# Layer-1 attention: score-maximum scratch area and its ordering on the Vector engine

A Trainium2 kernel in raw Bass, reviewed for correctness before it was run.

## The reference

~~~python
import numpy as np
import jax
import jax.numpy as jnp
def _softmax(x, axis=-1):
    return jax.nn.softmax(x, axis=axis)
def _gelu(x):
    return jax.nn.gelu(x, approximate=True)
def _silu(x):
    return jax.nn.silu(x)
def _sigmoid(x):
    return jax.nn.sigmoid(x)
def _layernorm(x, axis=-1, eps=1e-05):
    m = jnp.mean(x, axis=axis, keepdims=True)
    v = jnp.var(x, axis=axis, keepdims=True)
    return (x - m) / jnp.sqrt(v + eps)
def _scatter_add(tgt, idx, src, axis=0):
    return tgt.at[idx].add(src)
def _segment_sum(src, seg, n):
    return jax.ops.segment_sum(src, seg, n)
kernel_name = 'mk_seq_postln_d2_jaxref_r4_dfe70d'
def setup_inputs(seed: int=0):
    np.random.seed(seed)
    _w = jnp.asarray
    def _L0_attn_setup():
        import jax, jax.numpy as jnp
        import numpy as np
        B, L, D = (2, 512, 256)
        H, HD = (16, 64)
        LD = 64
        key = jax.random.key(seed)
        ks = jax.random.split(key, 6)
        s = lambda fan_in: 1.0 / np.sqrt(fan_in)
        x_bld = jax.random.normal(ks[0], (B, L, D), dtype=jnp.float32)
        Wq = jax.random.normal(ks[1], (D, H, HD), dtype=jnp.float32) * s(D)
        Wkv_down = jax.random.normal(ks[2], (D, LD), dtype=jnp.float32) * s(D)
        Wk_up = jax.random.normal(ks[3], (LD, H, HD), dtype=jnp.float32) * s(LD)
        Wv_up = jax.random.normal(ks[4], (LD, H, HD), dtype=jnp.float32) * s(LD)
        Wout = jax.random.normal(ks[5], (H, HD, D), dtype=jnp.float32) * s(H * HD)
        return {'x_bld': x_bld, 'Wq': Wq, 'Wkv_down': Wkv_down, 'Wk_up': Wk_up, 'Wv_up': Wv_up, 'Wout': Wout}
    _L0_attn_in = _L0_attn_setup()
    def _L0_ffn_setup():
        import jax, jax.numpy as jnp
        import numpy as np
        B, S, D = (2, 512, 256)
        I = 128
        E = 16
        TOP_K = 2
        def _mlp(x, wg, wu, wd):
            return jnp.einsum('bsi,id->bsd', jax.nn.silu(x @ wg) * (x @ wu), wd)
        key = jax.random.key(seed)
        ks = jax.random.split(key, 10)
        sc_d = 1.0 / np.sqrt(D)
        sc_i = 1.0 / np.sqrt(I)
        return {'x': jax.random.normal(ks[0], (B, S, D), dtype=jnp.float32), 'gate_w': jax.random.normal(ks[1], (D, E), dtype=jnp.float32) * sc_d, 'gate_b': jnp.zeros((E,), dtype=jnp.float32), 'shared_wg': jax.random.normal(ks[2], (D, I), dtype=jnp.float32) * sc_d, 'shared_wu': jax.random.normal(ks[3], (D, I), dtype=jnp.float32) * sc_d, 'shared_wd': jax.random.normal(ks[4], (I, D), dtype=jnp.float32) * sc_i, 'experts_wg': jax.random.normal(ks[5], (E, D, I), dtype=jnp.float32) * sc_d, 'experts_wu': jax.random.normal(ks[6], (E, D, I), dtype=jnp.float32) * sc_d, 'experts_wd': jax.random.normal(ks[7], (E, I, D), dtype=jnp.float32) * sc_i}
    _L0_ffn_in = _L0_ffn_setup()
    def _L1_attn_setup():
        import jax, jax.numpy as jnp
        import numpy as np
        B, T, D = (2, 512, 256)
        H = 16
        HD = D // H
        DL = 128
        NR = 64
        EPS = 1.1920929e-07
        def _rms_norm(x, w):
            ms = jnp.mean(jnp.square(x), axis=-1, keepdims=True)
            return x * jax.lax.rsqrt(ms + EPS) * w
        key = jax.random.key(seed)
        ks = jax.random.split(key, 10)
        s = 0.02
        return {'x': jax.random.normal(ks[0], (B, T, D), dtype=jnp.float32), 'W_DQ': jax.random.normal(ks[1], (DL, HD), dtype=jnp.float32) * s, 'W_UQ': jax.random.normal(ks[2], (HD, DL), dtype=jnp.float32) * s, 'W_DKV': jax.random.normal(ks[3], (2 * DL, HD), dtype=jnp.float32) * s, 'W_UKV': jax.random.normal(ks[4], (2 * HD, 2 * DL), dtype=jnp.float32) * s, 'W_QR': jax.random.normal(ks[5], (NR, HD), dtype=jnp.float32) * s, 'W_KR': jax.random.normal(ks[6], (NR, HD), dtype=jnp.float32) * s, 'W_O': jax.random.normal(ks[7], (HD, HD), dtype=jnp.float32) * s, 'q_norm_w': jnp.ones((HD,), dtype=jnp.float32), 'k_norm_w': jnp.ones((HD,), dtype=jnp.float32)}
    _L1_attn_in = _L1_attn_setup()
    def _L1_ffn_setup():
        import jax, jax.numpy as jnp
        import numpy as np
        import math
        BETA = 0.9
        THRESHOLD = 1.0
        NUM_STEPS = 5
        ALPHA = 2.0
        @jax.custom_vjp
        def spike_fn(u):
            return (u > 0).astype(u.dtype)
        def _spike_fwd(u):
            return (spike_fn(u), u)
        def _spike_bwd(u, g):
            s = jnp.pi / 2.0 * ALPHA * u
            return (g * (ALPHA / 2.0) / (1.0 + s * s),)
        spike_fn.defvjp(_spike_fwd, _spike_bwd)
        key = jax.random.key(seed)
        k1, k2, k3 = jax.random.split(key, 3)
        n_embd = 256
        x = jax.random.normal(k1, (4, 512, n_embd), dtype=jnp.float32)
        W_fc = jax.random.normal(k2, (4 * n_embd, n_embd), dtype=jnp.float32) / math.sqrt(n_embd)
        W_proj = jax.random.normal(k3, (n_embd, 4 * n_embd), dtype=jnp.float32) / math.sqrt(4 * n_embd)
        return {'x': x, 'W_fc': W_fc, 'W_proj': W_proj}
    _L1_ffn_in = _L1_ffn_setup()
    _d = {'L0_attn_x_bld': _L0_attn_in['x_bld'], 'L0_attn_Wq': _L0_attn_in['Wq'], 'L0_attn_Wkv_down': _L0_attn_in['Wkv_down'], 'L0_attn_Wk_up': _L0_attn_in['Wk_up'], 'L0_attn_Wv_up': _L0_attn_in['Wv_up'], 'L0_attn_Wout': _L0_attn_in['Wout'], 'L0_ffn_gate_w': _L0_ffn_in['gate_w'], 'L0_ffn_gate_b': _L0_ffn_in['gate_b'], 'L0_ffn_shared_wg': _L0_ffn_in['shared_wg'], 'L0_ffn_shared_wu': _L0_ffn_in['shared_wu'], 'L0_ffn_shared_wd': _L0_ffn_in['shared_wd'], 'L0_ffn_experts_wg': _L0_ffn_in['experts_wg'], 'L0_ffn_experts_wu': _L0_ffn_in['experts_wu'], 'L0_ffn_experts_wd': _L0_ffn_in['experts_wd'], 'L1_attn_W_DQ': _L1_attn_in['W_DQ'], 'L1_attn_W_UQ': _L1_attn_in['W_UQ'], 'L1_attn_W_DKV': _L1_attn_in['W_DKV'], 'L1_attn_W_UKV': _L1_attn_in['W_UKV'], 'L1_attn_W_QR': _L1_attn_in['W_QR'], 'L1_attn_W_KR': _L1_attn_in['W_KR'], 'L1_attn_W_O': _L1_attn_in['W_O'], 'L1_attn_q_norm_w': _L1_attn_in['q_norm_w'], 'L1_attn_k_norm_w': _L1_attn_in['k_norm_w'], 'L1_ffn_W_fc': _L1_ffn_in['W_fc'], 'L1_ffn_W_proj': _L1_ffn_in['W_proj']}
    _x0 = _d['L0_attn_x_bld']
    _d['L0_attn_x_bld'] = jax.random.normal(jax.random.fold_in(jax.random.key(seed), 1), (8, 512, 256), dtype=_x0.dtype)
    del _x0
    return _d
def reference(L0_attn_x_bld, L0_attn_Wq, L0_attn_Wkv_down, L0_attn_Wk_up, L0_attn_Wv_up, L0_attn_Wout, L0_ffn_gate_w, L0_ffn_gate_b, L0_ffn_shared_wg, L0_ffn_shared_wu, L0_ffn_shared_wd, L0_ffn_experts_wg, L0_ffn_experts_wu, L0_ffn_experts_wd, L1_attn_W_DQ, L1_attn_W_UQ, L1_attn_W_DKV, L1_attn_W_UKV, L1_attn_W_QR, L1_attn_W_KR, L1_attn_W_O, L1_attn_q_norm_w, L1_attn_k_norm_w, L1_ffn_W_fc, L1_ffn_W_proj):
    def _L0_attn_ref(x_bld, Wq, Wkv_down, Wk_up, Wv_up, Wout):
        import jax, jax.numpy as jnp
        import numpy as np
        B, L, D = (2, 512, 256)
        H, HD = (16, 64)
        LD = 64
        q_blhd = jnp.einsum('bld,dhk->blhk', x_bld, Wq)
        latent_bll = jnp.einsum('bld,dc->blc', x_bld, Wkv_down)
        k_blhd = jnp.einsum('blc,chk->blhk', latent_bll, Wk_up)
        v_blhd = jnp.einsum('blc,chk->blhk', latent_bll, Wv_up)
        attn = jnp.einsum('bqhd,bkhd->bhqk', q_blhd, k_blhd) / jnp.sqrt(jnp.asarray(HD, dtype=x_bld.dtype))
        l = x_bld.shape[1]
        mask = (jnp.arange(l)[None, :] <= jnp.arange(l)[:, None])[None, None]
        neg_inf = jnp.finfo(attn.dtype).min
        attn = jax.nn.softmax(jnp.where(mask, attn, neg_inf), axis=-1)
        y_blhd = jnp.einsum('bhqk,bkhd->bqhd', attn, v_blhd)
        return jnp.einsum('bqhd,hdo->bqo', y_blhd, Wout)
    def _L0_ffn_ref(x, gate_w, gate_b, shared_wg, shared_wu, shared_wd, experts_wg, experts_wu, experts_wd):
        import jax, jax.numpy as jnp
        import numpy as np
        B, S, D = (2, 512, 256)
        I = 128
        E = 16
        TOP_K = 2
        def _mlp(x, wg, wu, wd):
            return jnp.einsum('bsi,id->bsd', jax.nn.silu(x @ wg) * (x @ wu), wd)
        router_logits = jax.nn.sigmoid(x @ gate_w + gate_b)
        expert_values, expert_indices = jax.lax.top_k(router_logits, k=TOP_K)
        expert_values = expert_values / jnp.sum(expert_values, axis=-1, keepdims=True)
        hg = jnp.einsum('bsd,edi->bsei', x, experts_wg)
        hu = jnp.einsum('bsd,edi->bsei', x, experts_wu)
        all_outputs = jnp.einsum('bsei,eid->bsed', jax.nn.silu(hg) * hu, experts_wd)
        selected = jnp.take_along_axis(all_outputs, expert_indices[..., None], axis=2)
        expert_weighted = jnp.sum(expert_values[..., None] * selected, axis=2)
        return x + _mlp(x, shared_wg, shared_wu, shared_wd) + expert_weighted
    def _L1_attn_ref(x, W_DQ, W_UQ, W_DKV, W_UKV, W_QR, W_KR, W_O, q_norm_w, k_norm_w):
        import jax, jax.numpy as jnp
        import numpy as np
        B, T, D = (2, 512, 256)
        H = 16
        HD = D // H
        DL = 128
        NR = 64
        EPS = 1.1920929e-07
        def _rms_norm(x, w):
            ms = jnp.mean(jnp.square(x), axis=-1, keepdims=True)
            return x * jax.lax.rsqrt(ms + EPS) * w
        b, t, d = x.shape
        scale = HD ** (-0.5)
        xh = x.reshape(b, t, H, HD).transpose(0, 2, 1, 3)
        c_q = jnp.einsum('bhtd,ld->bhtl', xh, W_DQ)
        q_c = jnp.einsum('bhtl,dl->bhtd', c_q, W_UQ)
        q_c_norm = _rms_norm(q_c, q_norm_w)
        q_r = jnp.einsum('bhtd,rd->bhtr', q_c_norm, W_QR)
        q = jnp.concatenate([q_c_norm, q_r], axis=-1)
        c_kv = jnp.einsum('bhtd,ld->bhtl', xh, W_DKV)
        kv = jnp.einsum('bhtl,dl->bhtd', c_kv, W_UKV)
        k_c, v_c = (kv[..., :HD], kv[..., HD:])
        k_c_norm = _rms_norm(k_c, k_norm_w)
        k_r = jnp.einsum('bhtd,rd->bhtr', xh, W_KR)
        k = jnp.concatenate([k_c_norm, k_r], axis=-1)
        scores = jnp.einsum('bhqd,bhkd->bhqk', q, k) * scale
        causal = jnp.triu(jnp.full((t, t), -jnp.inf, dtype=scores.dtype), k=1)
        attn = jax.nn.softmax(scores + causal, axis=-1)
        ctx = jnp.einsum('bhqk,bhkd->bhqd', attn, v_c)
        out = jnp.einsum('bhtd,od->bhto', ctx, W_O)
        return out.transpose(0, 2, 1, 3).reshape(b, t, d)
    def _L1_ffn_ref(x, W_fc, W_proj):
        import jax, jax.numpy as jnp
        import numpy as np
        import math
        BETA = 0.9
        THRESHOLD = 1.0
        NUM_STEPS = 5
        ALPHA = 2.0
        @jax.custom_vjp
        def spike_fn(u):
            return (u > 0).astype(u.dtype)
        def _spike_fwd(u):
            return (spike_fn(u), u)
        def _spike_bwd(u, g):
            s = jnp.pi / 2.0 * ALPHA * u
            return (g * (ALPHA / 2.0) / (1.0 + s * s),)
        spike_fn.defvjp(_spike_fwd, _spike_bwd)
        h = jnp.square(jax.nn.relu(jnp.einsum('bsd,fd->bsf', x, W_fc)))
        y = jnp.einsum('bsf,df->bsd', h, W_proj)
        def step(mem, _):
            reset = jax.lax.stop_gradient(spike_fn(mem - THRESHOLD))
            mem_new = BETA * mem + y - reset * THRESHOLD
            spk = spike_fn(mem_new - THRESHOLD)
            return (mem_new, spk)
        mem0 = jnp.zeros_like(y)
        _, spks = jax.lax.scan(step, mem0, None, length=NUM_STEPS)
        return jnp.sum(spks, axis=0) / NUM_STEPS
    x = L0_attn_x_bld
    x = _layernorm(x + _L0_attn_ref(x, L0_attn_Wq, L0_attn_Wkv_down, L0_attn_Wk_up, L0_attn_Wv_up, L0_attn_Wout), axis=-1)
    x = _layernorm(x + _L0_ffn_ref(x, L0_ffn_gate_w, L0_ffn_gate_b, L0_ffn_shared_wg, L0_ffn_shared_wu, L0_ffn_shared_wd, L0_ffn_experts_wg, L0_ffn_experts_wu, L0_ffn_experts_wd), axis=-1)
    x = _layernorm(x + _L1_attn_ref(x, L1_attn_W_DQ, L1_attn_W_UQ, L1_attn_W_DKV, L1_attn_W_UKV, L1_attn_W_QR, L1_attn_W_KR, L1_attn_W_O, L1_attn_q_norm_w, L1_attn_k_norm_w), axis=-1)
    x = _layernorm(x + _L1_ffn_ref(x, L1_ffn_W_fc, L1_ffn_W_proj), axis=-1)
    return x
_drawn_inputs = setup_inputs
def setup_inputs(seed=0):
    import zlib
    import numpy as np
    out = dict(_drawn_inputs(seed))
    spreads = {'L0_ffn_gate_b': (0.0, 0.1),
     'L1_attn_q_norm_w': (1.0, 0.6),
     'L1_attn_k_norm_w': (1.0, 0.6)}
    factors = {'L1_attn_W_DQ': 8.0,
     'L1_attn_W_UQ': 8.0,
     'L1_attn_W_DKV': 8.0,
     'L1_attn_W_UKV': 8.0,
     'L1_attn_W_QR': 8.0,
     'L1_attn_W_KR': 8.0,
     'L1_attn_W_O': 8.0}
    for name, (base, spread) in spreads.items():
        noise = np.random.default_rng([zlib.crc32(name.encode()), seed]).standard_normal(out[name].shape)
        drawn = base * np.exp(spread * noise) if base else spread * noise
        out[name] = jnp.asarray(drawn.astype(out[name].dtype))
    for name, factor in factors.items():
        out[name] = (out[name] * factor).astype(out[name].dtype)
    return out
~~~

## The kernel before

This version failed with a data race:

~~~text
RaceCondition: Single-core race (core 0)
WRITE(a1_junk) without proper synchronization with prior op WRITE(a1_junk) which is DVE instruction #2644, but this WRITE is only synchronized with DVE instructions through #2642.
Prior Instruction I-13384 : DVE TENSOR_TENSOR_REDUCE_ADD_MIN wait:S[a1_score]>=1 out=[dt.float32@a1_junk_set:[[512, 128], [1, 128]], dt.float32@a1_negmax0_set:[[128, 128], [1, 1]]] in=[dt.float32@a1_ps_score0_set:[[512, 128], [1, 128]], dt.float32@c_mask_set+384:[[512, 128], [1, 128]], 300000000000000000000000000000000000000, -1] isa_opcode=174 verify=True op_name=TENSOR_TENSOR_REDUCE_ADD_MIN rd1_en=True subdim=0 shape=CustomDveShape.TTSS imm2=0.0 row=1 perf_max=0 stateful=False 
Current Instruction I-13385 : DVE TENSOR_TENSOR_REDUCE_ADD_MIN out=[dt.float32@a1_junk_set:[[512, 128], [1, 256]], dt.float32@a1_negmax0_set+1:[[128, 128], [1, 1]]] in=[dt.float32@a1_ps_score0_set+128:[[512, 128], [1, 256]], dt.float32@c_mask_set+256:[[512, 128], [1, 256]], 300000000000000000000000000000000000000, -1] isa_opcode=174 verify=True op_name=TENSOR_TENSOR_REDUCE_ADD_MIN rd1_en=True subdim=0 shape=CustomDveShape.TTSS imm2=0.0 row=1 perf_max=0 stateful=False 
~~~

Parts that the change does not touch are left out, as marked.

~~~python
from contextlib import ExitStack
import numpy as np
import concourse.bass as bass
from concourse import mybir
from concourse.alu_op_type import AluOpType as ALU
F32 = mybir.dt.float32
R32 = mybir.dt.float32r
U32 = mybir.dt.uint32
I32 = mybir.dt.int32
ACT = mybir.ActivationFunctionType
AX = mybir.AxisListType
P = 128
B, L, D = 8, 512, 256
KT = D // P
TT = L // P
NT = B * TT
H = 16
LD = 64
NPAIR = H // 2
E, I = 16, 128
NW = E + 1
HD = D // H
FF = 1024
NF = FF // P
LN_EPS = 1e-5
RMS_EPS = 1.1920929e-07
MASKED = -1.0e30
QOFF = [P * i * (i + 1) // 2 for i in range(TT + 1)]
TRI = QOFF[TT]
SGROUP = [[0, 1], [2], [3]]
SCOL = [0, P, 0, 0]
TGROUPS = [[0], [1, 3], [2]]
TCOL = {0: 0, 1: L, 3: L + 3 * P, 2: 2 * L}
TGCOL = [0, L, 2 * L]
TGLEN = [L, L, 2 * P]
class Held:
# ... lines 37 to 42 left out
    def sb(self, name, shape, dt=F32):
        return self.ctx.enter_context(self.nc.sbuf_tensor(f"{self.stage}_{name}", shape, dt))
    def ps(self, name):
        return self.ctx.enter_context(self.nc.psum_tensor(f"{self.stage}_{name}", [P, 512], F32))
    def sem(self, name, from1=False):
        self.sems.append(self.nc.alloc_semaphore(f"{self.stage}_{name}" + ("_from1" if from1 else "")))
# ... lines 49 to 54 left out
class Softmax:
    def __init__(self, S, C, ring, normed):
        self.C, self.ring, self.normed = C, ring, normed
        self.back = 3 if normed else 2
        self.prob = S.sb("prob", [P, 4, TRI])
        self.probT = S.sb("probT", [P, ring, TRI])
        self.negmax = S.sb("negmax", [P, 4, TT])
        self.rowsum, self.recip = (S.sb(n, [P, ring, TT]) for n in ("rowsum", "recip"))
        self.ps_score = [S.ps(f"ps_score{g}") for g in range(3)]
        self.ps_trans = [S.ps(f"ps_trans{g}") for g in range(2)]
        self.s_score, self.s_max, self.s_exp, self.s_recip, self.s_norm, self.s_trans, self.passed = (
            S.sem(n) for n in ("score", "max", "exp", "recip", "norm", "trans", "passed"))
        self.s_pt_act, self.s_pt_dve = S.sem("pt_act", True), S.sem("pt_dve", True)
    def scores(self, pe, n, h, product):
        for g, tiles in enumerate(SGROUP):
            if due(n * TT - TT + tiles[-1] + 1):
                pe.wait_ge(self.s_max, n * TT - TT + tiles[-1] + 1)
            for i in tiles:
                keys = P * (i + 1)
                at = SCOL[i]
                last = product(self.ps_score[g][:, at:at + keys], i, keys)
            last.then_inc(self.s_score, 1)
    def mask_max(self, dve, n, h):
        for g, tiles in enumerate(SGROUP):
            dve.wait_ge(self.s_score, n * 3 + g + 1)
            dve.sem_inc(self.passed, 1)
            for i in tiles:
                keys = P * (i + 1)
                at = SCOL[i]
                dve.tensor_tensor_reduce(
                    out=self.prob[:, h % 4, QOFF[i]:QOFF[i] + keys],
                    in0=self.ps_score[g][:, at:at + keys], in1=self.C.mask[:, L - keys:L], scale=-1.0,
                    scalar=3.0e38, op0=ALU.add, op1=ALU.min,
                    accum_out=self.negmax[:, h % 4, i:i + 1]).then_inc(self.s_max, 1)
    def exps(self, act, n, h):
        for i in range(TT):
            act.wait_ge(self.s_max, n * TT + i + 1)
            at = self.prob[:, h % 4, QOFF[i]:QOFF[i + 1]]
            act.activation(at, at, ACT.Exp, scale=-1.0, bias=self.negmax[:, h % 4, i:i + 1],
                           accum_out=self.rowsum[:, h % self.ring, i:i + 1]).then_inc(self.s_exp, 1)
    def normalise(self, dve, n, h):
# ... lines 96 to 99 left out
        for i in range(TT):
            at = self.prob[:, h % 4, QOFF[i]:QOFF[i + 1]]
            dve.tensor_scalar(at, at, self.recip[:, r, i:i + 1], None, ALU.mult
                              ).then_inc(self.s_norm, 1)
    def transposes(self, pe, n, h, groups):
        for g in groups:
# ... lines 106 to 113 left out
            for k, i in [(k, i) for k in TGROUPS[g] for i in range(k, TT)]:
                col = TCOL[k] - TGCOL[g] + P * (i - k)
                last = pe.transpose(self.ps_trans[(3 * h + g) % 2][:, col:col + P],
                                    self.prob[:, h % 4, QOFF[i] + P * k:QOFF[i] + P * (k + 1)],
                                    self.C.ident[:])
            last.then_inc(self.s_trans, 1)
# ... lines 120 to 172 left out
def layer0_attention(nc, X, C, A, meanwhile):
    with ExitStack() as ctx:
        S = Held(nc, ctx, "a0")
# ... lines 176 to 178 left out
        with ExitStack() as pctx:
            W = Held(nc, pctx, "a0w")
# ... lines 181 to 248 left out
        LAG = 7
        NEXT, VALUES, OUT = H - 2, 4, {H + 4: (0, 1), H + 5: (2, 3)}
        with nc.Block() as blk:
# ... lines 252 to 288 left out
            def _(pe):
                def project(b, p):
# ... lines 291 to 295 left out
                    last.then_inc(s_q, 1)
                def product(b, h, out, i, keys):
                    p = h // 2
                    if i == 0:
# ... lines 300 to 304 left out
                    q = qs[:, p % 2, h % 2, P * i:P * (i + 1)]
                    pe.matmul(out, q, kh[:, 0:keys], start=True, stop=False)
                    return pe.matmul(out, q, kl[:, 0:keys], start=False, stop=True)
                def attend(b, p):
                    sm.need_probT(pe, b * H + 2 * p + 1)
# ... lines 310 to 363 left out
            def _(act):
# ... lines 365 to 368 left out
                def values(b):
                    act.wait_ge(s_v, b + 1)
                    act.activation(latv[:], ps_y[:, 0:TT * LD].rearrange("p (t c) -> p t c", t=TT),
                                   ACT.Copy).then_inc(s_latv, 1)
                def keys(b):
                    act.wait_ge(s_lat, b + 1)
                    if due(b * (3 * H)):
                        act.wait_ge(sm.s_score, b * (3 * H))
                    act.activation(kh[:], ps_kv[:], ACT.Copy).then_inc(s_kh, 1)
                def slot(b, h):
# ... lines 379 to 384 left out
                    if h == H - 1 and more:
                        keys(b + 1)
                    if 5 <= h < H + 5 and h % 2:
                        outputs(b, (h - 5) // 2)
                    if h == VALUES:
                        values(b)
                def outputs(b, p):
# ... lines 392 to 394 left out
                    act.activation(yT[:, p, :], ps_y[:], ACT.Copy).then_inc(s_yc, 1)
                keys(0)
                q_high(0, 0)
                start_at_one(act, sm.s_pt_act, s_yc)
                over_batches(slot, act, LAG)
            @blk.vector
            def _(dve):
                def q_low(b, p):
                    for c in range(2):
                        rows = slice(LD * c, LD * (c + 1))
                        dve.wait_ge(s_qhi, b * (2 * NPAIR) + 2 * p + c + 1)
                        dve.tensor_tensor(qlow[rows, p % 2, :], ps_q[rows, :],
                                          qs[rows, p % 2, c, :].bitcast(F32),
                                          ALU.subtract).then_inc(s_qlo, 1)
                def keys(b):
                    dve.wait_ge(s_kh, b + 1)
                    dve.tensor_tensor(kl[:], ps_kv[:], kh[:].bitcast(F32), ALU.subtract
                                      ).then_inc(s_kl, 1)
                def slot(b, h):
# ... lines 414 to 419 left out
                    if h == H - 1 and more:
                        keys(b + 1)
                    for t in OUT.get(h, ()):
                        if t == 0:
# ... lines 424 to 426 left out
                    if h == H + 6:
                        ln.write(dve, b)
                keys(0)
                q_low(0, 0)
                start_at_one(dve, ln.s_sum, ln.s_x, sm.s_pt_dve)
# ... lines 432 to 437 left out
class LayerNorm:
# ... lines 439 to 452 left out
    def statistics(self, dve, b, t):
# ... lines 454 to 456 left out
        dve.bn_aggr(self.mv[:, t, :], self.stats[:, t, :]).then_inc(self.s_mv, 1)
    def root(self, pool, b, at=0, n=None):
        n = n or self.n
        pool.wait_ge(self.s_mv, b * n + n)
        pool.sem_inc(self.passed_pool, 1)
        rstd = self.rstd[:, at:at + n]
        pool.tensor_scalar(rstd, self.mv[:, at:at + n, 1], LN_EPS, None, ALU.add).then_inc(self.s_var, 1)
        pool.wait_ge(self.s_var, b + 1)
        pool.sem_inc(self.passed_pool, 1)
# ... lines 466 to 472 left out
NS = 80
SLOTS = NS * P
GT = 4
GL = GT * P
NG = NT // GT
NZ = 16
# ... lines 479 to 511 left out
class ExpertStore:
    def __init__(self, nc, ctx):
        S = Held(nc, ctx, "es")
# ... lines 515 to 524 left out
        self.Z = nc.dram_tensor("slot_in", (SLOTS, D), F32).ap()
        self.Y = nc.dram_tensor("slot_out", (SLOTS, D), F32).ap()
# ... lines 527 to 553 left out
def logits_of(nc, X, xs_all, logits, C, ES):
    with ExitStack() as ctx:
        S = Held(nc, ctx, "m1")
        F = Features(S, C, X)
# ... lines 558 to 618 left out
def shared_expert(nc, X, xs_all, base, slot, ES):
    with ExitStack() as ctx:
        S = Held(nc, ctx, "m2")
# ... lines 622 to 702 left out
def route(nc, logits, slot, weight, tile_expert, ES):
    with ExitStack() as ctx:
        S = Held(nc, ctx, "mr")
# ... lines 706 to 800 left out
def experts(nc, tile_expert, C, ES):
    Z, Y, wgu, wd = ES.Z, ES.Y, ES.wgu, ES.wd
    with ExitStack() as ctx:
        S = Held(nc, ctx, "m3")
        R, AHEAD = 8, 4
# ... lines 806 to 938 left out
def combine(nc, X, base, slot, weight, C, Y):
    with ExitStack() as ctx:
        S = Held(nc, ctx, "m4")
        R = 3
        CT = 2 * GT
# ... lines 944 to 989 left out
def layer0_experts(nc, X, ES, C):
    with ExitStack() as ctx:
        S = Held(nc, ctx, "m")
# ... lines 993 to 1000 left out
            route(nc, logits, slot, weight, tile_expert, ES)
            shared_expert(nc, X, xs_all, base, slot, ES)
        experts(nc, tile_expert, C, ES)
        combine(nc, X, base, slot, weight, C, ES.Y)
HH = 8
SQ, SK, SV, SG = range(4)
HV = 32
QUAD = 4
def fold_layer1(nc, C, A):
    w = C.sb("w", [P, 4, P])
    qk_norm = C.sb("qk_norm", [P, 2])
    mean8 = C.sb("mean8", [P, HH])
    with ExitStack() as ctx:
        W = Held(nc, ctx, "a1w")
        wdq, wuqT = W.sb("wdq", [P, P]), W.sb("wuqT", [P, P])
        wdkv, wukT, wuvT = W.sb("wdkv", [P, 2, P]), W.sb("wukT", [P, 2, P]), W.sb("wuvT", [P, 2, HD])
        wkr, wqr = W.sb("wkr", [64, P]), W.sb("wqr", [64, P])
        woT, vc, block = W.sb("woT", [HD, P]), W.sb("vc", [HD, P]), W.sb("block", [P, P])
        ps = [W.ps(f"ps{i}") for i in range(5)]
        s_w, s_p, s_c, s_v = W.sem("w"), W.sem("p"), W.sem("c"), W.sem("v")
        with nc.Block() as blk:
            @blk.sync
            def _(sp):
                loads = [(wdq[:], A["wdq"]), (wuqT[:], A["wuqT"]),
                         (wdkv[:], A["wdkv"].rearrange("(c p) d -> p c d", p=P)),
                         (wukT[:], A["wukT"].rearrange("(c p) d -> p c d", p=P)),
                         (wuvT[:], A["wuvT"].rearrange("(c p) d -> p c d", p=P)),
                         (wkr[:], A["wkr"]), (wqr[:], A["wqr"]), (woT[:], A["woT"]),
                         (block[:], A["block"]), (qk_norm[:], A["qk_norm"]), (mean8[:], A["mean8"])]
                for dst, src in loads:
                    sp.dma_start(dst, src).then_inc(s_w, 16)
                if due(16 * len(loads)):
                    sp.wait_ge(s_w, 16 * len(loads))
            @blk.tensor
            def _(pe):
                if due(16 * 11):
                    pe.wait_ge(s_w, 16 * 11)
                pe.matmul(ps[0][:, 0:P], wdq[:], wuqT[:], start=True, stop=True).then_inc(s_p, 1)
                for c in range(2):
                    last = pe.matmul(ps[1][:, 0:P], wdkv[:, c, :], wukT[:, c, :], start=c == 0, stop=c == 1)
                last.then_inc(s_p, 1)
                pe.matmul(ps[2][:, 0:P], wkr[:], wqr[:], start=True, stop=True).then_inc(s_p, 1)
                for c in range(2):
                    last = pe.matmul(ps[3][0:HD, 0:P], wuvT[:, c, :], wdkv[:, c, :], start=c == 0, stop=c == 1)
                last.then_inc(s_p, 1)
                pe.wait_ge(s_v, 1)
                pe.matmul(ps[4][:, 0:P], vc[:], woT[:], start=True, stop=True).then_inc(s_p, 1)
            @blk.vector
            def _(dve):
                if due(16 * 11):
                    dve.wait_ge(s_w, 16 * 11)
                dve.tensor_scalar(qk_norm[:, 0:1], qk_norm[:, 0:1], HD ** -0.5, None, ALU.mult
                                  ).then_inc(s_c, 1)
                for n, (bank, to) in enumerate(((0, SQ), (1, SK), (2, SG))):
                    dve.wait_ge(s_p, n + 1)
                    dve.tensor_tensor(w[:, to, :], ps[bank][:, 0:P], block[:], ALU.mult).then_inc(s_c, 1)
                dve.wait_ge(s_p, 4)
                dve.tensor_copy(vc[:], ps[3][0:HD, 0:P]).then_inc(s_v, 1)
                dve.wait_ge(s_p, 5)
                dve.tensor_tensor(w[:, SV, :], ps[4][:, 0:P], block[:], ALU.mult).then_inc(s_c, 1)
    return w, qk_norm, mean8
NQ = 5
NV = 4
NHEADS = B * H
NQUADS = NHEADS // QUAD
NFRONT = B * KT
KCOL = [0, L, L + 3 * P, L + 5 * P]
KLEN = [L, 3 * P, 2 * P, P]
BACK = 7
ONE = 4 * HD
def layer1_attention(nc, X, folded, C, A):
    bounce = nc.dram_tensor("bounce", (2, 4, P, L), F32).ap()
    with ExitStack() as ctx:
        S = Held(nc, ctx, "a1")
        w, qk_norm, mean8 = folded
        xs = [S.sb(f"xs{k}", [P, L]) for k in range(KT)]
        raw = S.sb("raw", [P, 2, L])
        sq = S.sb("sq", [P, 2, L])
        ms = S.sb("ms", [P, 2, TT, HH])
        roots = S.sb("roots", [P, 2, TT, P])
        fin = sq
        words = [S.sb(f"words{m}", [P, L], R32) for m in range(4)]
        QS = [S.sb(f"qs{j}", [P, QUAD, L], R32) for j in range(NQ)]
        KS = [S.sb(f"ks{j}", [P, QUAD, L], R32) for j in range(NQ)]
        V = [S.sb(f"v{j}", [P, TT, HH, HV]) for j in range(NV)]
        junk = S.sb("junk", [P, L])
        negmax = [S.sb(f"negmax{j}", [P, P]) for j in range(2)]
        shift = [S.sb(f"shift{j}", [QUAD * TT, P], R32) for j in range(2)]
        probT = S.sb("probT", [P, 2 * QUAD, TRI])
        yq = S.sb("yq", [P, L])
        recip = S.sb("recip", [P, TT, QUAD])
        part = S.sb("part", [P, TT, QUAD, HD])
        stats, mv, rstd = S.sb("stats", [P, TT, 6]), S.sb("mv", [P, TT, 2]), S.sb("rstd", [P, TT])
        ps_score = [S.ps(f"ps_score{g}") for g in range(3)]
        ps_st = [S.ps(f"ps_st{g}") for g in range(2)]
        ps_a, ps_b, ps_y = S.ps("ps_a"), S.ps("ps_b"), S.ps("ps_y")
        s_fill, s_clear, s_one = S.sem("fill"), S.sem("clear"), S.sem("one")
        s_turn, s_xs, s_raw, s_rawc, s_sq = (S.sem(n) for n in ("turn", "xs", "raw", "rawc", "sq"))
        s_ms, s_msc, s_root, s_wide, s_g = (S.sem(n) for n in ("ms", "msc", "root", "wide", "g"))
        s_bc, s_fin, s_kn, s_hi, s_lo = (S.sem(n) for n in ("bc", "fin", "kn", "hi", "lo"))
        s_v, s_vc = S.sem("v"), S.sem("vc")
        s_wr = [S.sem("wr0"), S.sem("wr1")]
        s_rd = [S.sem(f"rd{j}") for j in range(NQ)]
        s_score, s_max, s_st, s_stc = (S.sem(n) for n in ("score", "max", "st", "stc"))
        s_shift, s_cut = S.sem("shift"), S.sem("cut")
        s_y, s_yc, s_yt, s_recip, s_part, s_sum = (S.sem(n) for n in ("y", "yc", "yt", "recip", "part", "sum"))
        s_stat, s_mv, s_var, s_rstd, s_x = (S.sem(n) for n in ("stat", "mv", "var", "rstd", "x"))
        SLOTS_ALL = range(-2 * HH, NHEADS + 21)
        CLEARED = 3 * NQ + 2
        def front_of(n):
            f = n // HH + 2
            return (f, n % HH) if f < NFRONT else None
        def turned(n):
            return (n - 5) // QUAD if 5 <= n < NHEADS + 5 and n % QUAD == 1 else None
        def st_item(n, r):
            return 3 * (n - BACK) + r + (n - 1) // QUAD
        def turn_item(u):
            return 3 * max(0, QUAD * u + 5 - BACK) + u
        def used(u):
            return st_item(QUAD * u + QUAD - 1 + BACK, 2) + 1
        with nc.Block() as blk:
            @blk.sync
            def _(sp):
                sp.wait_ge(s_clear, CLEARED)
                def spread(f):
                    k = f % 2
                    if f >= 2:
                        for u in (2 * f - 4, 2 * f - 3):
                            sp.wait_ge(s_rd[u % NQ], 9 * 16 * (u // NQ + 1))
                    for m, when in ((0, s_hi), (1, s_lo), (2, s_hi), (3, s_lo)):
                        sp.wait_ge(when, f * 2 + m // 2 + 1)
                        sp.dma_start(bounce[k, m], words[m][:].bitcast(F32)).then_inc(s_wr[k], 16)
                def fill(u):
                    f, j = u // 2, u % NQ
                    k = f % 2
                    sp.wait_ge(s_wr[k], 64 * (f // 2 + 1))
                    if u >= NQ:
                        sp.wait_ge(s_st, used(u - NQ))
                    sp.dma_start(QS[j][ONE:ONE + 1, :, :].rearrange("o j t -> o (j t)").bitcast(F32),
                                 QS[j][ONE + 32:ONE + 33, :, :].rearrange("o j t -> o (j t)").bitcast(F32)
                                 ).then_inc(s_rd[j], 16)
                    half = slice(QUAD * (u % 2), QUAD * (u % 2 + 1))
                    for c in range(4):
                        rows = slice(HD * c, HD * (c + 1))
                        for buf, m in ((QS[j], c % 2), (KS[j], 2 + c // 2)):
                            sp.dma_start(buf[rows, :, :].bitcast(F32),
                                         bounce[k, m].rearrange("(h d) t -> d h t", d=HD)[:, half, :]
                                         ).then_inc(s_rd[j], 16)
                def shifts(u):
                    sp.wait_ge(s_stc, turn_item(u) + 1)
                    sp.dma_start(QS[u % NQ][ONE:ONE + 1, :, :].rearrange("o j t -> o (j t)").bitcast(F32),
                                 shift[u % 2][:].bitcast(F32)).then_inc(s_shift, 16)
                for n in SLOTS_ALL:
                    front = front_of(n)
                    if turned(n) is not None:
                        shifts(turned(n))
                    if front and front[1] == 7:
                        spread(front[0])
                    if n % HH == 7 and n + 9 < NHEADS:
                        fill((n + 9) // QUAD)
                    if n % HH == 3 and n >= -5 and n + 9 < NHEADS:
                        fill((n + 9) // QUAD)
            @blk.gpsimd
            def _(pool):
                for j in range(NV):
                    pool.memset(V[j][:, :, :, HD:HV], 1.0).then_inc(s_one, 1)
                def front(f, step):
                    if step in (2, 3):
                        a, n = step - 2, f * 2 + step - 2
                        pool.wait_ge(s_msc, n + 1)
                        at = ms[:, a, :, :].rearrange("p t h -> p (t h)")
                        pool.tensor_tensor(at, at, C.minus_half[:, 0:TT * HH], ALU.pow).then_inc(s_root, 1)
                        pool.wait_ge(s_root, n + 1)
                        if n >= 2:
# ... lines 1175 to 1185 left out
                def cut(m):
                    r = m % (2 * QUAD)
                    upper = probT[:, r, 0:2 * L].rearrange("p (c q) -> p c q", c=2)[:, :, 0:P]
                    lower = probT[:, r, KCOL[2]:TRI].rearrange("p (c q) -> p c q", q=P)[:, 0:3:2, :]
                    for at, when in ((upper, 1), (lower, 2)):
                        pool.wait_ge(s_stc, st_item(m + BACK, when) + 1)
                        pool.affine_select(out=at, in_=at, pattern=[[0, 2], [1, P]], compare_op=ALU.is_ge,
                                           fill=0.0, base=0, channel_multiplier=-1).then_inc(s_cut, 1)
                for n in SLOTS_ALL:
# ... lines 1195 to 1205 left out
            def _(pe):
# ... lines 1207 to 1248 left out
                def scores(n):
# ... lines 1250 to 1252 left out
                    for g, tiles in enumerate(SGROUP):
                        if n:
                            pe.wait_ge(s_max, (n - 1) * TT + tiles[-1] + 1)
                        for i in tiles:
                            keys = P * (i + 1)
                            last = pe.matmul(ps_score[g][:, SCOL[i]:SCOL[i] + keys],
                                             QS[u % NQ][:, j, P * i:P * (i + 1)], KS[u % NQ][:, j, 0:keys],
                                             start=True, stop=True)
                        last.then_inc(s_score, 1)
                def turn_max(u):
                    pe.wait_ge(s_max, TT * QUAD * (u + 1))
                    item = turn_item(u)
                    if item >= 2:
# ... lines 1266 to 1332 left out
                        act.activation(sq[:, a, :], raw[:, a, :], ACT.Square).then_inc(s_sq, 1)
                    elif step == 5:
                        act.wait_ge(s_v, f + 1)
                        if f >= NV:
                            act.wait_ge(s_y, 2 * (f - NV) + 2)
                        act.activation(V[f % NV][:, :, :, 0:HD],
                                       ps_a[:].rearrange("p (t h d) -> p t h d", t=TT, h=HH),
                                       ACT.Copy).then_inc(s_vc, 1)
                    elif step in (6, 7):
                        a = step - 6
                        if a:
                            act.wait_ge(s_kn, f + 1)
                        else:
                            act.wait_ge(s_fin, f * 2 + 1)
                        if f >= 1:
                            act.wait_ge(s_wr[(f - 1) % 2], 64 * ((f - 1) // 2 + 1))
                        act.activation(words[2 * a][:], fin[:, a, :], ACT.Copy).then_inc(s_hi, 1)
                def keep_max(u):
                    item = turn_item(u)
                    act.wait_ge(s_st, item + 1)
                    if u >= 2:
                        act.wait_ge(s_shift, 16 * (u - 1))
                    act.activation(shift[u % 2][:], ps_st[item % 2][0:QUAD * TT, 0:P], ACT.Copy).then_inc(s_stc, 1)
                def exps(m):
                    r8 = m % (2 * QUAD)
                    if m >= 2 * QUAD and m % QUAD == 0:
                        act.wait_ge(s_y, m // QUAD - 1)
                    for r, (col, width) in enumerate(((KCOL[0], L), (KCOL[1], 3 * P), (KCOL[2], 3 * P))):
                        item = st_item(m + BACK, r)
                        act.wait_ge(s_st, item + 1)
                        act.activation(probT[:, r8, col:col + width], ps_st[item % 2][:, 0:width], ACT.Exp
                                       ).then_inc(s_stc, 1)
                for n in SLOTS_ALL:
                    if turned(n) is not None:
                        keep_max(turned(n))
                    if front_of(n):
                        front(*front_of(n))
                    if BACK <= n < NHEADS + BACK:
                        exps(n - BACK)
                    if n >= 12 and n % QUAD == 2 and (n - 14) // QUAD < NQUADS:
                        u = (n - 14) // QUAD
                        act.wait_ge(s_y, u + 1)
                        if u >= 1:
                            act.wait_ge(s_yt, u)
                        act.activation(yq[:], ps_y[:], ACT.Copy).then_inc(s_yc, 1)
            @blk.vector
            def _(dve):
                for buf in QS + KS:
                    dve.memset(buf[ONE:P, :, :].bitcast(F32), 0.0).then_inc(s_clear, 1)
                for buf in negmax:
                    dve.memset(buf[:], 0.0).then_inc(s_clear, 1)
                dve.wait_ge(s_clear, 2 * NQ)
                for buf in KS:
                    dve.memset(buf[ONE:ONE + 1, :, :].bitcast(F32), 1.0).then_inc(s_clear, 1)
                def front(f, step):
                    if step in (1, 2):
                        dve.wait_ge(s_raw, f * 2 + step)
                        if f >= 1:
                            dve.wait_ge(s_fin, f * 2)
                        dve.tensor_copy(raw[:, step - 1, :], ps_b[:]).then_inc(s_rawc, 1)
                    if step in (2, 3):
                        a = step - 2
                        dve.wait_ge(s_ms, f * 2 + a + 1)
                        if f >= 1:
                            dve.wait_ge(s_wide, f * 2)
                        dve.tensor_scalar(ms[:, a, :, :].rearrange("p t h -> p (t h)"),
                                          ps_a[:, 0:TT * HH], RMS_EPS, None, ALU.add).then_inc(s_msc, 1)
                    elif step in (6, 7):
                        a = step - 6
                        dve.wait_ge(s_bc, f * 2 + a + 1)
                        dve.scalar_tensor_tensor(fin[:, a, :], raw[:, a, :], qk_norm[:, a:a + 1],
                                                 ps_a[:], ALU.mult, ALU.mult).then_inc(s_fin, 1)
                        if a:
                            dve.wait_ge(s_fin, f * 2 + 2)
                            dve.wait_ge(s_g, f + 1)
                            dve.tensor_tensor(fin[:, 1, :], fin[:, 1, :], ps_b[:], ALU.add).then_inc(s_kn, 1)
                def mask_max(n):
                    u, j = n // QUAD, n % QUAD
                    if j == 0 and u >= 2:
                        dve.wait_ge(s_st, turn_item(u - 2) + 1)
                    for g, tiles in enumerate(SGROUP):
                        dve.wait_ge(s_score, n * 3 + g + 1)
                        for i in tiles:
                            keys = P * (i + 1)
                            at = SCOL[i]
                            dve.tensor_tensor_reduce(
                                out=junk[:, 0:keys], in0=ps_score[g][:, at:at + keys],
                                in1=C.mask[:, L - keys:L], scale=-1.0, scalar=3.0e38, op0=ALU.add,
                                op1=ALU.min, accum_out=negmax[u % 2][:, TT * j + i:TT * j + i + 1]
                            ).then_inc(s_max, 1)
                def outputs(u):
                    b, cols = u // QUAD, slice(QUAD * HD * (u % QUAD), QUAD * HD * (u % QUAD + 1))
                    y = ps_y[:].rearrange("p (t j d) -> p t j d", t=TT, j=QUAD)
                    dve.wait_ge(s_yt, u + 1)
                    dve.reciprocal(recip[:], y[:, :, :, HD]).then_inc(s_recip, 1)
                    dve.wait_ge(s_recip, u + 1)
                    dve.tensor_tensor(part[:], y[:, :, :, 0:HD],
                                      recip[:].unsqueeze(3).to_broadcast([P, TT, QUAD, HD]),
                                      ALU.mult).then_inc(s_part, 1)
                    dve.wait_ge(s_part, u + 1)
                    at = X[:, b * TT:(b + 1) * TT, cols].rearrange("p t (j d) -> p t j d", d=HD)
                    dve.tensor_tensor(at, at, part[:], ALU.add).then_inc(s_sum, 1)
                def statistics(b):
                    dve.wait_ge(s_sum, QUAD * (b + 1))
                    for t in range(TT):
                        dve.bn_stats(stats[:, t, :], X[:, b * TT + t, :]).then_inc(s_stat, 1)
                    if b >= 1:
                        dve.wait_ge(s_x, b * TT)
                    for t in range(TT):
                        dve.wait_ge(s_stat, b * TT + t + 1)
                        dve.bn_aggr(mv[:, t, :], stats[:, t, :]).then_inc(s_mv, 1)
                def write(b):
                    dve.wait_ge(s_rstd, b + 1)
                    for t in range(TT):
                        at = X[:, b * TT + t, :]
                        dve.tensor_scalar(at, at, mv[:, t, 0:1], rstd[:, t:t + 1], ALU.subtract, ALU.mult
                                          ).then_inc(s_x, 1)
                for n in SLOTS_ALL:
                    if 0 <= n < NHEADS:
                        mask_max(n)
                    if front_of(n):
                        front(*front_of(n))
                    if n >= 12 and n % QUAD == 3 and (n - 15) // QUAD < NQUADS:
                        outputs((n - 15) // QUAD)
                    if n >= 28 and (n - 27) % H == 0:
                        statistics((n - 27) // H)
                    if n >= 28 and (n - 30) % H == 0:
                        write((n - 30) // H)
                dve.wait_ge(s_x, B * TT)
def layer1_ffn(nc, X, C, A):
    STEPS, BETA, THRESHOLD = 5, 0.9, 1.0
    with ExitStack() as ctx:
        S = Held(nc, ctx, "f1")
        F = Features(S, C, X)
        wfc = S.sb("wfc", [P, KT, FF])
        wpj = S.sb("wpj", [P, NF, D])
        hid = [S.sb(f"hid{j}", [P, NF, GL]) for j in range(2)]
        pos = [S.sb(f"pos{j}", [P, GL]) for j in range(2)]
        cur = S.sb("cur", [P, GL])
        acc = S.sb("acc", [P, GL])
        mem, nxt = S.sb("mem", [P, GL]), S.sb("nxt", [P, GL])
        ln = LayerNorm(S, C, X, GT)
        ps_h = [S.ps(f"ps_h{j}") for j in range(2)]
        ps_y = [S.ps(f"ps_y{c}") for c in range(2)]
        s_wfc0, s_wfc, s_wpj, s_h, s_pos, s_hid, s_y, s_cur = (
            S.sem(n) for n in ("wfc0", "wfc", "wpj", "h", "pos", "hid", "y", "cur"))
        s_v, s_store = S.sem("v"), S.sem("store")
        V_STEPS = 3 * (STEPS - 1) + 1
        with nc.Block() as blk:
            @blk.sync
            def _(sp):
                wfcT = A["wfcT"].rearrange("(k p) f -> p k f", p=P)
                for cols, sem in ((slice(0, 2 * P), s_wfc0), (slice(2 * P, FF), s_wfc)):
                    sp.dma_start(wfc[:, :, cols], wfcT[:, :, cols]).then_inc(sem, 16)
                sp.dma_start(wpj[:], A["wpjT"].rearrange("(k p) d -> p k d", p=P)).then_inc(s_wpj, 16)
                out = A["out"].rearrange("b (t p) d -> p (b t) d", p=P)
                with sp.Fori(0, NG) as g:
                    sp.wait_ge(ln.s_x, g * GT + GT + 1)
                    sp.sem_inc(F.passed, 1)
                    sp.dma_start(out[:, bass.ds(g * GT, GT), :], X[:, bass.ds(g * GT, GT), :]
                                 ).then_inc(s_store, 16)
                if due(16 * NG):
                    sp.wait_ge(s_store, 16 * NG)
            @blk.gpsimd
            def _(pool):
                F.fetch(pool, 0, 0)
                F.fetch(pool, 1, 1)
                with pool.Fori(1, NG // 2) as r:
                    for j in range(2):
                        F.fetch(pool, r * 2 + j, j)
                        ln.root(pool, r * 2 + j - 2)
                for g in range(NG - 2, NG):
# ... lines 1505 to 1561 left out
            def _(dve):
                start_at_one(dve, ln.s_sum, ln.s_x)
                with dve.Fori(0, NG) as g:
                    for c in range(2):
# ... lines 1566 to 1572 left out
                        for i in range(STEPS - 1):
                            at = base + 3 * i + 1
                            dve.scalar_tensor_tensor(nxt[:], m[:], BETA, cur[:], ALU.mult, ALU.add
                                                     ).then_inc(s_v, 1)
                            dve.wait_ge(s_v, at + 1)
                            dve.scalar_tensor_tensor(mem[:], m[:], THRESHOLD, nxt[:], ALU.is_gt,
                                                     ALU.subtract, reverse1=True).then_inc(s_v, 1)
                            dve.wait_ge(s_v, at + 2)
                            dve.scalar_tensor_tensor(acc[:], mem[:], THRESHOLD, acc[:], ALU.is_gt,
                                                     ALU.add).then_inc(s_v, 1)
                            dve.wait_ge(s_v, at + 3)
                            m = mem
                        tiles = bass.ds(g * GT + 2 * c, 2)
# ... lines 1586 to 1595 left out
def build(nc, A):
    with ExitStack() as ctx:
        C = Held(nc, ctx, "c")
        X = C.sb("X", [P, NT, D])
# ... lines 1600 to 1612 left out
        with ExitStack() as ectx:
            ES = ExpertStore(nc, ectx)
# ... lines 1615 to 1631 left out
def laid_out(i):
    a0, f0, a1, f1 = "L0_attn_", "L0_ffn_", "L1_attn_", "L1_ffn_"
    eight = lambda a: np.tile(a, (1, HH))
    out = {
# ... lines 1636 to 1646 left out
        "qk_norm": np.stack([np.tile(i[a1 + "q_norm_w"], HH), np.tile(i[a1 + "k_norm_w"], HH)], 1),
# ... lines 1648 to 1650 left out
def kernel(**inputs):
# ... lines 1652 to 1655 left out
    A = {k: nc.dram_tensor(f"in_{k}", v.shape, mybir.dt.from_np(v.dtype), kind="ExternalInput").ap()
         for k, v in arrays.items()}
    A["out"] = nc.dram_tensor("out", (B, L, D), F32, kind="ExternalOutput").ap()
# ... lines 1659 to 1662 left out
~~~

## The change

The Vector engine's masked maximum must write an elementwise output that nothing reads, and all four query tiles of a head wrote it to the same columns of `junk`. The change gives each query tile its own columns, laid out by `QOFF` as in layer 0, so tiles of one head no longer overlap. Before a tile's columns are reused by the next head, the engine waits on `s_max` for that tile of the previous head. The rest of the layer's software pipeline is kept as it was.

~~~diff
--- before.py
+++ after.py
@@ -1082,9 +1082,9 @@
         words = [S.sb(f"words{m}", [P, L], R32) for m in range(4)]
         QS = [S.sb(f"qs{j}", [P, QUAD, L], R32) for j in range(NQ)]
         KS = [S.sb(f"ks{j}", [P, QUAD, L], R32) for j in range(NQ)]
         V = [S.sb(f"v{j}", [P, TT, HH, HV]) for j in range(NV)]
-        junk = S.sb("junk", [P, L])
+        junk = S.sb("junk", [P, TRI])
         negmax = [S.sb(f"negmax{j}", [P, P]) for j in range(2)]
         shift = [S.sb(f"shift{j}", [QUAD * TT, P], R32) for j in range(2)]
         probT = S.sb("probT", [P, 2 * QUAD, TRI])
         yq = S.sb("yq", [P, L])
@@ -1414,10 +1414,12 @@
                         dve.wait_ge(s_score, n * 3 + g + 1)
                         for i in tiles:
                             keys = P * (i + 1)
                             at = SCOL[i]
+                            if n:
+                                dve.wait_ge(s_max, (n - 1) * TT + i + 1)
                             dve.tensor_tensor_reduce(
-                                out=junk[:, 0:keys], in0=ps_score[g][:, at:at + keys],
+                                out=junk[:, QOFF[i]:QOFF[i + 1]], in0=ps_score[g][:, at:at + keys],
                                 in1=C.mask[:, L - keys:L], scale=-1.0, scalar=3.0e38, op0=ALU.add,
                                 op1=ALU.min, accum_out=negmax[u % 2][:, TT * j + i:TT * j + i + 1]
                             ).then_inc(s_max, 1)
                 def outputs(u):
~~~

## The check

The check is the build for the chip, then a run in the instruction-level simulator with its race detector on. The run must end, and the outputs must be finite and agree with the reference within bounds. The ways it can end:

A. it passes
B. a data race: two accesses to the same memory (SBUF, PSUM or DRAM) that nothing orders, a PSUM bank conflict among them
C. a semaphore race: a wait that different increments can meet, or an increment or clear that is not ordered with a wait and can change what the wait sees
D. deadlock or hang: instructions wait on each other for ever, whether the build finds the cycle, the simulator stops, or the run times out
E. NaN or inf turns up in an output or on the way
F. wrong values: finite, but they differ from the reference by more than the check allows
G. a read of memory that was never written or still holds another tile's data, or an access out of bounds
H. the build refuses the kernel: no space, an operand or instruction that the hardware rules do not allow, or a check of the builder such as low-precision accumulation
I. the chip stops the program with an error

## The review, before the run

**The reported race.** Tile `i` now writes `junk[:, QOFF[i]:QOFF[i + 1]]`, which is 0:128, 128:384, 384:768 and 768:1280. The widths equal `keys`, and the four ranges are disjoint. Across heads, `dve.wait_ge(s_max, (n - 1) * TT + i + 1)` names exactly the increment of tile `i` of head `n-1`. Only the Vector engine increments `s_max`, once per tile, so the wait is met by work already issued and cannot block. Closed.

**`negmax`.** Columns `TT * j + i` are distinct within a quad. Reuse after two quads is guarded by `dve.wait_ge(s_st, turn_item(u - 2) + 1)`. The initial memsets reach the first reduction through `s_clear` = 17, the fill DMAs, `s_rd` and `s_score`. Safe.

**Item counts.** `turn_item` gives 0 and 7 for u = 0 and 1. `st_item(7,0)` = 1 and `st_item(9,0)` = 8. These are consistent.

**DMA semaphores.** `fill` issues nine DMAs, matching `9 * 16`. `spread(f)` runs at slot 8f-9, when the latest fill issued is 2f-1, so no later fill can top up the `s_rd` it waits on. Successive `shifts` are separated through PE's work on the earlier quad. Safe.

**`shift`, `probT`, `V`.** The guards `s_shift >= 16*(u-1)`, `s_y >= m//4 - 1` and `s_y >= 2*(f-NV)+2` name the right earlier quads, and PE reaches those at earlier slots.

**`outputs`.** `part` is rewritten only after `s_recip` of the same quad, which follows the previous add on the same engine. `recip` is covered by `s_part`. Safe.

**Space.** `junk` grows by 3,072 bytes per partition. The layer's own tensors come to 174,544 bytes. `X` takes 32,768, the mask 2,048, and the folded weights about 2,088. With an identity of 512 and `minus_half` of at least 128, the total is about 212,090. The Trainium skill's SBUF page gives about 208 KiB usable, which is 212,992 bytes. It fits by under 1 KiB, and some constants are not shown.

**Numerics.** The diagonal blocks are cut after the exponential with `q - p >= 0`, and the maximum is subtracted through the ones row. Rounding of the shift cancels in the ratio.

**The rest of the Vector loop.** The earlier run stopped at head 0, so the later slots of this loop have no evidence behind them.

- `outputs(u)` runs at n = 4u+15, so batch 0 finishes with `outputs(3)` at n = 27.
- The next step is `if n >= 28 and (n - 27) % H == 0: statistics((n - 27) // H)` with H = 16.
- From 27 on, the values of n that satisfy the remainder are 27, 43, 59, up to 139. The guard rejects 27, so `statistics` runs for b = 1 to 7 and never for b = 0.
- `write` uses `n >= 28 and (n - 30) % H == 0`, so `write(0)` does run, at n = 30. Its first line is `dve.wait_ge(s_rstd, b + 1)`, which needs `s_rstd >= 1`.

`s_mv` is incremented only by the `bn_aggr` inside `statistics`. The pool code that produces `rstd` is not shown, but it needs those variances. `LayerNorm.root` in the same file waits for `s_mv` to reach the full batch.

With `statistics(0)` absent, `s_mv` is 0 at slot 30. The first call that would raise it sits at n = 43, later in the same in-order Vector stream. Vector waits for the pool and the pool waits for Vector. PE, ACT and SP then stall behind `s_max` and `s_part`.

Even past that point, `statistics(1)` waits for `s_stat >= 5` when only four increments exist. There is no way through.

**Least trusted place:** the `n >= 28` guard on `statistics`. A race in unshown PE or pool code before slot 30, or SBUF space at the build, are the rivals for failing first.

A 3%, B 10%, C 2%, D 72%, E 1%, F 2%, G 2%, H 7%, I 1%

Forecast: D

## The result

The version deadlocked.

~~~text
DeadlockException: Deadlock detected!
simulate(): machine quiescent with 19 timeline(s) still parked — deadlock:
  core 0 I-12331: parked on SemWait { wait: SyncWait { sync_type: semaphore, id: 116, ant_name: Some("a1_kn"), wait_mode: sem_ge_imm, wait_value: Some(6), wait_reg: None }, receive_overhead_ns: 4 }
  core 0 I-13822: parked on SemWait { wait: SyncWait { sync_type: semaphore, id: 143, ant_name: Some("a1_rstd"), wait_mode: sem_ge_imm, wait_value: Some(1), wait_reg: None }, receive_overhead_ns: 7 }
  core 0 I-13823: parked on DeviceAcquire { device: Engine { engine: DVE, component: WAIT_STAGE }, role: OTHER, parts: DeviceParts { mask: 65535, mode: 0 } }
  core 0 I-13824: parked on DeviceAcquire { device: Engine { engine: DVE, component: WAIT_STAGE }, role: OTHER, parts: DeviceParts { mask: 65535, mode: 0 } }
  core 0 I-13825: parked on DeviceAcquire { device: Engine { engine: DVE, component: WAIT_STAGE }, role: OTHER, parts: DeviceParts { mask: 65535, mode: 0 } }
  core 0 I-13827: parked on DeviceAcquire { device: Engine { engine: DVE, component: WAIT_STAGE }, role: OTHER, parts: DeviceParts { mask: 65535, mode: 0 } }
  core 0 I-7495: parked on SemWait { wait: SyncWait { sync_type: semaphore, id: 118, ant_name: Some("a1_lo"), wait_mode: sem_ge_imm, wait_value: Some(11), wait_reg: None }, receive_overhead_ns: 0 }
  core 0 I-8073: parked on SemWait { wait: SyncWait { sync_type: semaphore, id: 141, ant_name: Some("a1_mv"), wait_mode: sem_ge_imm, wait_value: Some(4), wait_reg: None }, receive_overhead_ns: 35 }
  core 0 I-8075: parked on DeviceAcquire { device: Engine { engine: Pool, component: WAIT_STAGE }, role: OTHER, parts: DeviceParts { mask: 65535, mode: 0 } }
  core 0 I-8077: parked on DeviceAcquire { device: Engine { engine: Pool, component: WAIT_STAGE }, role: OTHER, parts: DeviceParts { mask: 65535, mode: 0 } }
  core 0 I-8079: parked on DeviceAcquire { device: Engine { engine: Pool, component: WAIT_STAGE }, role: OTHER, parts: DeviceParts { mask: 65535, mode: 0 } }
  core 0 I-8081: parked on DeviceAcquire { device: Engine { engine: Pool, component: WAIT_STAGE }, role: OTHER, parts: DeviceParts { mask: 65535, mode: 0 } }
  core 0 I-8083: parked on DeviceAcquire { device: Engine { engine: Pool, component: WAIT_STAGE }, role: OTHER, parts: DeviceParts { mask: 65535, mode: 0 } }
  core 0 I-8085: parked on DeviceAcquire { device: Engine { engine: Pool, component: WAIT_STAGE }, role: OTHER, parts: DeviceParts { mask: 65535, mode: 0 } }
[cut]
~~~

## The repair

A later version passed the same check. Against the failing version:

~~~diff
--- before.py
+++ after.py
@@ -1099,27 +1099,27 @@
         s_ms, s_msc, s_root, s_wide, s_g = (S.sem(n) for n in ("ms", "msc", "root", "wide", "g"))
         s_bc, s_fin, s_kn, s_hi, s_lo = (S.sem(n) for n in ("bc", "fin", "kn", "hi", "lo"))
         s_v, s_vc = S.sem("v"), S.sem("vc")
         s_wr = [S.sem("wr0"), S.sem("wr1")]
         s_rd = [S.sem(f"rd{j}") for j in range(NQ)]
         s_score, s_max, s_st, s_stc = (S.sem(n) for n in ("score", "max", "st", "stc"))
         s_shift, s_cut = S.sem("shift"), S.sem("cut")
         s_y, s_yc, s_yt, s_recip, s_part, s_sum = (S.sem(n) for n in ("y", "yc", "yt", "recip", "part", "sum"))
         s_stat, s_mv, s_var, s_rstd, s_x = (S.sem(n) for n in ("stat", "mv", "var", "rstd", "x"))
-        SLOTS_ALL = range(-2 * HH, NHEADS + 21)
+        SLOTS_ALL = range(-2 * HH, NHEADS + 15)
         CLEARED = 3 * NQ + 2
         def front_of(n):
             f = n // HH + 2
             return (f, n % HH) if f < NFRONT else None
         def turned(n):
             return (n - 5) // QUAD if 5 <= n < NHEADS + 5 and n % QUAD == 1 else None
         def st_item(n, r):
-            return 3 * (n - BACK) + r + (n - 1) // QUAD
+            return 3 * (n - BACK) + r + min(NQUADS, (n - 1) // QUAD)
         def turn_item(u):
             return 3 * max(0, QUAD * u + 5 - BACK) + u
         def used(u):
             return st_item(QUAD * u + QUAD - 1 + BACK, 2) + 1
         with nc.Block() as blk:
             @blk.sync
             def _(sp):
                 sp.wait_ge(s_clear, CLEARED)
                 def spread(f):
@@ -1450,21 +1450,21 @@
                         dve.tensor_scalar(at, at, mv[:, t, 0:1], rstd[:, t:t + 1], ALU.subtract, ALU.mult
                                           ).then_inc(s_x, 1)
                 for n in SLOTS_ALL:
                     if 0 <= n < NHEADS:
                         mask_max(n)
                     if front_of(n):
                         front(*front_of(n))
                     if n >= 12 and n % QUAD == 3 and (n - 15) // QUAD < NQUADS:
                         outputs((n - 15) // QUAD)
-                    if n >= 28 and (n - 27) % H == 0:
+                    if n >= 27 and (n - 27) % H == 0:
                         statistics((n - 27) // H)
-                    if n >= 28 and (n - 30) % H == 0:
+                    if n >= 30 and (n - 30) % H == 0:
                         write((n - 30) // H)
                 dve.wait_ge(s_x, B * TT)
 def layer1_ffn(nc, X, C, A):
     STEPS, BETA, THRESHOLD = 5, 0.9, 1.0
     with ExitStack() as ctx:
         S = Held(nc, ctx, "f1")
         F = Features(S, C, X)
         wfc = S.sb("wfc", [P, KT, FF])
         wpj = S.sb("wpj", [P, NF, D])
~~~

## Which parts matter

Each of these was run through the same check:

- only the part of the repair at lines 1108 to 1108 (from `SLOTS_ALL = range(-2 * HH, NHEADS + 21)`) of the failing version: deadlocked, as before
- only the part of the repair at lines 1116 to 1116 (from `return 3 * (n - BACK) + r + (n - 1) // QUAD`) of the failing version: deadlocked, as before
- only the part of the repair at lines 1459 to 1461 (from `if n >= 28 and (n - 27) % H == 0:`) of the failing version: deadlocked, as before
- the repair without its part at lines 1108 to 1108 (from `SLOTS_ALL = range(-2 * HH, NHEADS + 21)`) of the failing version: passed the check
- the repair without its part at lines 1116 to 1116 (from `return 3 * (n - BACK) + r + (n - 1) // QUAD`) of the failing version: deadlocked, as before
- the repair without its part at lines 1459 to 1461 (from `if n >= 28 and (n - 27) % H == 0:`) of the failing version: deadlocked, as before

## Why

Two faults in the slot schedule of `layer1_attention` each hang the kernel. Neither lies in the lines of the change. The `junk` edit removed the race of the earlier version, which had stopped at head 0, and the run then reached the first hang.

**First fault: the guard on `statistics`.** The line is `if n >= 28 and (n - 27) % H == 0:`, with H = 16. From 27 on, the remainder holds at n = 27, 43, 59 and so on up to 139. The guard drops 27, so `statistics(0)` is never emitted.

The line for `write` has the same guard, but its remainder holds at n = 30. So `write(0)` is emitted.

In the Vector stream the order is therefore:

- slot 27: `outputs(3)`, with no `statistics(0)` after it;
- slot 30: `write(0)`, whose first line is `dve.wait_ge(s_rstd, b + 1)`, a wait for 1;
- slot 43: `statistics(1)`, the first printed call that increments `s_mv`.

The message shows both sides: a wait on `a1_rstd` for 1, and a Pool-side wait on `a1_mv` for 4. Vector waits in slot 30 for the pool's first `rstd`. The pool waits for four variances, and the only printed lines that signal them stand after slot 30 in the same in-order Vector stream. The pool's lines are left out, but the printed value 4 equals one batch of TT tiles.

Other parked waits fit slot 31. The value 6 on `a1_kn` is `f + 1` for f = 5, which the ACT code waits for at n = 31. The value 11 on `a1_lo` is `spread(5)`, also at n = 31. The line that increments `s_lo` is not printed.

**Second fault: `st_item` overcounts at the tail.** The term `(n - 1) // QUAD` counts the turn items issued by slot n. Turns are issued only while `5 <= n < NHEADS + 5`, so the last is at n = 129 and there are 32. At n = 133 and 134, where `exps` still runs for heads 126 and 127, the term gives 33.

The printed increments of `s_stc` are 32 from `keep_max` and 3 × 128 from `exps`, 416 in all. The last `cut` waits for `st_item(134, 2) + 1` = 381 + 2 + 33 + 1 = 417. The last `exps` waits for the same number on `s_st`.

**What the repair does.** `n >= 27` emits `statistics(0)`. `min(NQUADS, (n - 1) // QUAD)` brings the last wait down to 416. The part runs decide: either of these alone still deadlocks, and the two together pass. Both are real cures, since one restores a missing computation and the other makes the waits match the increments.

The new `SLOTS_ALL` has nothing to do with it. The repair passes without it, and the last useful slot, 142, lies in both ranges. Changing the `write` guard to `n >= 30` selects the same slots as before, because 28 and 29 never satisfy the remainder. This follows from arithmetic; it was not run apart from the line above it.

**Not settled.** The messages of the part runs are not shown, so it is arithmetic that places the second hang at the tail. Which engine would park first there depends on PE and Pool lines that are left out.

## On a chip

The same stream would hang on a chip, because, as far as the printed lines and the message show, the wait on `s_rstd` depends on instructions that stand behind it in the same in-order Vector queue. The Trainium skill's page on debugging hangs names an unsatisfiable set of semaphore waits as a cause of kernel hangs; the kernel itself was not run on a chip.

## The review in hindsight

The review named the first fault and its cycle. The deciding step was to list the slots that meet each remainder, 27 against 30, and compare them with the shared guard of 28, instead of reading the two lines as alike.

It has a real gap. Under item counts it says "`turn_item` gives 0 and 7 for u = 0 and 1. `st_item(7,0)` = 1 and `st_item(9,0)` = 8. These are consistent." Only the first trips were sampled, and the formula was taken to hold to the end. The printed bound `5 <= n < NHEADS + 5` ends the turns at 32, while `exps` runs to n = 134. Evaluating `st_item(134, 2) + 1` gives 417, against 416 printed increments of `s_stc`. That would have shown a second hang, which the part runs confirm is there.

A smaller slip is "PE, ACT and SP then stall behind `s_max` and `s_part`". The message shows waits on `a1_kn` and `a1_lo`, which fit ACT and SP in slot 31; the part of the message shown does not identify a wait of PE.

## What to carry to other kernels

In a schedule driven by a slot number, list the slots that each guard really admits, first and last, and check that the producer of every wait is emitted at all and, where the chain of waits leads back to the waiting engine's own queue, that it stands earlier in that queue. Evaluate a closed-form item count at the last trip as well as the first, and compare the largest wait with the total number of increments, since a term can go on growing after its producer has stopped. When an early failure is fixed, read the rest of the stream afresh: the earlier run never reached it.
